# Expert feed-forward, causal attention, then a second expert feed-forward pass

A Trainium2 kernel in raw Bass, and a series of changes to it. Each change is traced through the code, then its result is given.

The rows stay in the SBUF tensor `x` and are worked in chunks of 512 rows, first through a routed expert feed-forward, then through causal attention over 16 heads, then through the feed-forward again. The tensor engine does the matmuls and transposes into eight PSUM banks, the scalar engine evaluates activations and writes most high parts of the split operands, and the vector engine does statistics, routing, softmax scaling and most low parts; the gpsimd engine forms the low part of `z`. Before attention, each head's query and key weights are fused into a block of `mh`, and its value and output weights into a block of `bh`, by way of the two `psG` banks. The causal mask is added to a diagonal score block by a bfloat16 matmul of `ident_bf` with `mask_bf`, both halves of the tensor `half`. Every cross-engine dependency is an explicit semaphore count, with loads counted 16 per DMA.

## The inputs

The reference program's inputs, by name, type and shape:

~~~text
L0_attn_x: float32 [8, 512, 128]
L0_attn_Wq: float32 [128, 1024]
L0_attn_Wk: float32 [128, 1024]
L0_attn_Wv: float32 [128, 1024]
L0_attn_Wo: float32 [1024, 128]
L0_ffn_gate_weight: float32 [32, 128]
L0_ffn_gate_bias: float32 [32]
L0_ffn_w_gate: float32 [32, 128, 64]
L0_ffn_w_up: float32 [32, 128, 64]
L0_ffn_w_down: float32 [32, 64, 128]
L0_ffn_shared_w_gate: float32 [128, 64]
L0_ffn_shared_w_up: float32 [128, 64]
L0_ffn_shared_w_down: float32 [64, 128]
L0_ffn_anchor_w_gate: float32 [16, 128, 32]
L0_ffn_anchor_w_up: float32 [16, 128, 32]
L0_ffn_anchor_w_down: float32 [16, 32, 128]
~~~

## The kernel

This version passes the check below. Parts that the changes do not touch are left out, as marked.

~~~python
from contextlib import ExitStack
import numpy as np
import concourse.bass as bass
from concourse import mybir
ALU = mybir.AluOpType
ACT = mybir.ActivationFunctionType
AX = mybir.AxisListType
F32 = mybir.dt.float32
F32R = mybir.dt.float32r
BF16 = mybir.dt.bfloat16
U32 = mybir.dt.uint32
P = 128
TB = 4
CH = TB * P
E, G, TOPK, MI = 32, 4, 6, 64
EG = E // G
L, AI = 16, 32
ROWS = 64
HT = (E * MI + L * AI + MI + P - 1) // P
H, DK = 16, 64
LAG = 3
NEG = -1.0e30
EPS = 1e-5
KB_OFF = [0, 640 + 128, 1152, 640]
PT_W = 1408
PW = TB * (TB + 1) // 2 * P
CONV_GROUPS = 3
GT = HT // CONV_GROUPS
def constants():
    ident = np.eye(P, dtype=np.float32)
    sel = np.zeros((P, HT, P), np.float32)
    for row in range(HT * P):
        if row < E * MI:
            src = row // MI
        elif row < E * MI + L * AI:
            src = E + (row - E * MI) // AI
        else:
            src = E + L
        sel[src, row // P, row % P] = 1.0
        sel[ROWS + src, row // P, row % P] = 1.0
    mask = np.where(np.arange(P)[None, :] > np.arange(P)[:, None], NEG, 0.0)
    iota = np.broadcast_to(np.arange(E, dtype=np.float32)[None, :, None], (P, E, TOPK))
    tie = np.broadcast_to((np.arange(G)[None, :] < np.arange(G)[:, None]), (P, TB, G, G))
    small = np.concatenate([ident, mask, iota.reshape(P, -1), tie.reshape(P, -1)], 1)
    return small.astype(np.float32), sel.reshape(P, -1)
def build(nc, x_in, wg_in, wu_in, wd_in, gate_in, bias_in, wqT_in, wkT_in, wvT_in, wo_in,
          small_in, sel_in, out):
    T = x_in.shape[0]
    NT = T // P
    NC = T // CH
    HC = HT * P
    ctx = ExitStack()
    with ctx:
        def sb(name, shape, dt=F32):
            return ctx.enter_context(nc.sbuf_tensor(name, shape, dt))
        def sem(name):
            return ctx.enter_context(nc.semaphore(name))
        small = sb("small", [P, 2 * P + E * TOPK + TB * G * G])
        ident = small[:, 0:P]
        iota = small[:, 2 * P:2 * P + E * TOPK].rearrange("p (e k) -> p e k", e=E)
        tie = small[:, 2 * P + E * TOPK:].rearrange("p (t a b) -> p t a b", t=TB, a=G)
        half = sb("half", [P, 2 * P], BF16)
        ident_bf, mask_bf = half[:, 0:P], half[:, P:2 * P]
        sel = sb("sel", [P, HC], F32R)
        gate_w = sb("gate_w", [P, E])
        bias = sb("bias", [P, E])
        wg = [sb(f"wg_{n}", [P, HC], F32R) for n in ("hi", "lo")]
        wu = [sb(f"wu_{n}", [P, HC], F32R) for n in ("hi", "lo")]
        wd = [sb(f"wd_{n}", [P, HC], F32R) for n in ("hi", "lo")]
        stage = sb("stage", [P, 2, 3, GT * P])
        attn_w = stage[:, :, :, :].rearrange("p a b c -> p (a b c)")[:, 0:4 * H * DK] \
            .rearrange("p (w j d) -> p w j d", w=4, j=H // 2)
        mh = [sb(f"m_{n}", [P, H * P], F32R) for n in ("hi", "lo")]
        bh = sb("b_h", [P, H * P])
        x = sb("x", [P, NT, P])
        bn = sb("bn", [P, TB, 6])
# ... lines 77 to 81 left out
        newton = sb("newton", [P, NT])
        pace = sb("pace", [P, 1])
        rstd = sb("rstd", [P, NT])
        xn = sb("xn", [P, TB, P])
# ... lines 86 to 99 left out
        topf = sb("topf", [P, TB, 8])
        onehot = sb("onehot", [P, TB, E, TOPK])
        chosen = sb("chosen", [P, TB, E])
        wts = sb("wts", [P, TB, E])
# ... lines 104 to 123 left out
        NZ = 5
        pT_flat = [t[:, :, :].rearrange("p a b -> p (a b)") for t in pT]
        zp = [[t[:, i * CH:(i + 1) * CH] for i in range(NZ)] for t in pT_flat]
        bank = [ctx.enter_context(nc.psum_tensor(f"bank{i}", [P, 512], F32)) for i in range(8)]
        psG, psU, psW, psY, psM = bank[0:2], bank[2:4], bank[4:6], bank[6], bank[7]
        psS, psPT, psYh, psC, psO = bank[0:2], bank[2:5], bank[5], bank[6], bank[7]
        names = """consts_loaded sel_loaded attn_w_loaded
            wsplit_hi wsplit_lo stat_dve stat_act stat_rows stat_bn cw_const
            xn_ready xT_ps xT_sb logits_ps sigmoid_done route cwT_ps cwT_sb xT_hi xT_lo
            gate_up_ps spread_ps silu_done gated_done z_done z_hi z_lo down_ps
            y_evac yT_ps x_added
            mb_ps mb_hi mb_lo zeroed
            a_xn a_xT_ps a_xT_sb a_xT_hi a_xT_lo a_xres a_xn_hi a_xn_lo
            yh_ps yh_hi yh_lo s_ps max_done exp_done rec_done norm_done
# ... lines 138 to 142 left out
        def f32(ap):
            return ap.bitcast(F32)
        def mm3(pe, o, w, m, start, stop):
            pe.matmul(o, w[0], m[0], start=start, stop=False, skip_group_check=True)
            pe.matmul(o, w[0], m[1], start=False, stop=False, skip_group_check=True)
            return pe.matmul(o, w[1], m[0], start=False, stop=stop, skip_group_check=True)
        def tiles(g, j):
            return g * HT + j + 1
        def two_ago(g, j):
            return g * HT + (j - 1 if j > 1 else -j)
        def part_slot(j):
            return j % 4 if j < HT - 1 else 4
        def part_slot_free(g, j):
            return tiles(g, j) - (HT if j == HT - 1 else 4 if j > 3 else 5)
        ROUTE = 40
        def weight_heads(k):
            k %= H // TB
            return [(k // 2) * 2 * TB + 2 * i + k % 2 for i in range(TB)]
        def head_columns(t, k):
            h = weight_heads(k)[0]
            return t[:, :].rearrange("p (j two d) -> p j two d", two=2, d=P)[:, h // 2:h // 2 + TB, h % 2, :]
        @block.sync
        def _(sp):
            def load_group(sp, k):
                cols = slice(k * GT * P, (k + 1) * GT * P)
                for w, src in enumerate((wg_in, wu_in, wd_in)):
                    sp.dma_start(stage[:, k % 2, w, :], src[:, cols]).then_inc(w_loads[k], 16)
            sp.dma_start(small[:, :], small_in).then_inc(s["consts_loaded"], 16)
            sp.dma_start(gate_w[:, :], gate_in).then_inc(s["consts_loaded"], 16)
            sp.dma_start(bias[:, :], bias_in.partition_broadcast(P)).then_inc(s["consts_loaded"], 16)
            for c in range(NC):
                sp.dma_start(x[:, c * TB:(c + 1) * TB, :],
                             x_in[c * CH:(c + 1) * CH, :].rearrange("(t p) d -> p t d", p=P)) \
                    .then_inc(x_loads[c], 16)
                if c < 2:
                    load_group(sp, c)
            for k in range(2, CONV_GROUPS):
                sp.wait_ge(s["wsplit_lo"], 3 * (k - 1))
                load_group(sp, k)
            sp.wait_ge(s["wsplit_lo"], 3 * CONV_GROUPS)
            for w, src in enumerate((wqT_in, wkT_in, wvT_in, wo_in)):
                sp.dma_start(attn_w[:, w, :, :], src.rearrange("(j p) d -> p j d", p=P)) \
                    .then_inc(s["attn_w_loaded"], 16)
            with sp.Fori(0, NC) as c:
                sp.wait_ge(s["x_added"], (c + NC) + 1)
                sp.dma_start(out[bass.ds(c * CH, CH), :].rearrange("(t p) d -> p t d", p=P),
                             x[:, bass.ds(c * TB, TB), :]).then_inc(s["stored"], 16)
            sp.wait_ge(s["stored"], 16 * NC)
        @block.tensor
        def _(pe):
            def to_columns(dst, src, n=TB):
                for t in range(n):
                    m = pe.transpose(dst[:, t * P:(t + 1) * P], src[:, t, :], ident)
                return m
            def prep_xT(g):
                pe.wait_ge(s["xn_ready"], g + 1)
                to_columns(psM, xn).then_inc(s["xT_ps"], 1)
            def prep_logits(g):
                pe.wait_ge(s["xT_sb"], g + 1)
                for t in range(TB):
                    m = pe.matmul(psM[:, t * E:(t + 1) * E], xT[:, t * P:(t + 1) * P], gate_w[:, :],
                                  start=True, stop=True, skip_group_check=True)
                m.then_inc(s["logits_ps"], 1)
            def prep_cwT(g):
                pe.wait_ge(s["route"], (g + 1) * ROUTE)
                to_columns(psM, cw2).then_inc(s["cwT_ps"], 1)
            def gate_up(g, j, first):
# ... lines 210 to 212 left out
                if not (first and j < 2):
                    pe.wait_ge(s["silu_done"], two_ago(g, j))
                    pe.wait_ge(s["gated_done"], two_ago(g, j))
                c = slice(j * P, (j + 1) * P)
                mm3(pe, psG[j % 2][:, :], [w[:, c] for w in wg], [t[:, :] for t in xTp], True, True)
                mm3(pe, psU[j % 2][:, :], [w[:, c] for w in wu], [t[:, :] for t in xTp], True, True) \
                    .then_inc(s["gate_up_ps"], 1)
            def spread(g, j, first):
                if j == 0:
                    pe.wait_ge(s["cwT_sb"], g + 1)
                if not (first and j < 2):
                    pe.wait_ge(s["z_done"], two_ago(g, j))
                pe.matmul(psW[j % 2][:, :], sel[:, j * P:(j + 1) * P], cwT[:, :],
                          start=True, stop=True).then_inc(s["spread_ps"], 1)
            def down(g, j, first):
                pe.wait_ge(s["z_hi"], tiles(g, j))
                pe.wait_ge(s["z_lo"], tiles(g, j))
                if j == 0 and not first:
                    pe.wait_ge(s["y_evac"], g)
                c = slice(j * P, (j + 1) * P)
                mm3(pe, psY[:, :], [w[:, c] for w in wd], [zp[0][part_slot(j)], zp[1][part_slot(j)]],
                    j == 0, j == HT - 1).then_inc(s["down_ps"], 1)
            def post_yT(g):
                pe.wait_ge(s["y_evac"], g + 1)
                to_columns(psM, yT.rearrange("p (t d) -> p t d", t=TB)).then_inc(s["yT_ps"], 1)
# ... lines 238 to 277 left out
            def a_prep(b):
                pe.wait_ge(s["a_xn"], b + 1)
                to_columns(psYh, xn).then_inc(s["a_xT_ps"], 1)
            def head_y(b, h):
                n = b * H + h
                if h == 0:
                    pe.wait_ge(s["a_xT_hi"], b + 1)
                    pe.wait_ge(s["a_xT_lo"], b + 1)
                else:
                    pe.wait_ge(s["yh_lo"], n)
                c = slice(h * P, (h + 1) * P)
                mm3(pe, psYh[:, :], [w[:, c] for w in mh], [t[:, :] for t in xTp], True, True) \
                    .then_inc(s["yh_ps"], 1)
            def head_scores(b, h, qb, first):
# ... lines 292 to 297 left out
                ps = psS[qb % 2]
                q = slice(qb * P, (qb + 1) * P)
                mm3(pe, ps[:, 0:w], [t[:, h % 2, q] for t in yh], [t[:, 0:w] for t in xTp], True, False)
                pe.matmul(ps[:, q], ident_bf, mask_bf, start=False, stop=True,
                          skip_group_check=True).then_inc(s["s_ps"], 1)
            def head_probT(b, h, part, first):
# ... lines 304 to 311 left out
                for i, (kb, q) in enumerate(blocks):
                    o = q * (q + 1) // 2 * P + kb * P
                    m = pe.transpose(psPT[part][:, i * P:(i + 1) * P], prob[:, h % 2, o:o + P], ident)
                m.then_inc(s["pT_ps"], 1)
            def head_pv(b, h, kb, first):
# ... lines 317 to 335 left out
            def head_out(b, h, first):
                n = b * H + h
                pe.wait_ge(s["ctx_sb"], n + 1)
                if h == 0 and not first:
                    pe.wait_ge(s["out_added"], b)
                for t in range(TB):
                    m = pe.matmul(psO[:, t * P:(t + 1) * P], ctxT[:, h % 2, t * P:(t + 1) * P],
                                  bh[:, h * P:(h + 1) * P], start=(h == 0 and t == 0),
                                  stop=(h == H - 1 and t == TB - 1), skip_group_check=True)
                m.then_inc(s["out_ps"], 1)
            def attn_slot(b, sl, first, last):
                nxt = lambda k: (b, sl + k) if sl + k < H else (b + 1, sl + k - H)
                prv = lambda k: (b, sl - k) if sl >= k else (b - 1, sl - k + H)
                have_y = not (last and sl + 2 >= H)
                have_s = not (last and sl + 1 >= H)
                have_v = not (first and sl < 1)
                have_o = not (first and sl < 2)
                if have_s:
                    head_scores(*nxt(1), 3, False)
                if sl == 11 and not last:
                    pe.wait_ge(s["a_xT_sb"], b + 2)
                if have_y and sl + 2 != H:
                    head_y(*nxt(2))
                if have_v:
                    head_pv(*prv(1), 0, first and sl < 2)
                if sl == 10 and not last:
                    pe.wait_ge(s["yh_lo"], b * H + 13)
                    a_prep(b + 1)
                head_probT(b, sl, 0, first)
                if have_s:
                    head_scores(*nxt(1), 2, False)
                head_probT(b, sl, 1, first)
                if have_v:
                    head_pv(*prv(1), 1, first)
                if have_s:
                    head_scores(*nxt(1), 1, False)
                head_probT(b, sl, 2, first)
                if have_s:
                    head_scores(*nxt(1), 0, False)
                if have_v:
                    head_pv(*prv(1), 2, first)
                    head_pv(*prv(1), 3, first)
                if have_o:
                    head_out(*prv(2), first and sl - 2 < H)
                if have_y and sl + 2 == H:
                    head_y(*nxt(2))
            def attention():
                pe.wait_ge(s["attn_w_loaded"], 64)
                for k in range(2 * H // TB):
                    if k == 0:
                        pe.wait_ge(s["gated_done"], NC * HT)
                    if k > 1:
                        pe.wait_ge(s["mb_hi"], k - 1)
                        pe.wait_ge(s["mb_lo"], min(k - 1, H // TB))
                    for i in range(TB):
                        h = weight_heads(k)[i]
                        r = slice((h % 2) * DK, (h % 2) * DK + DK)
                        a, c = (0, 1) if k < H // TB else (2, 3)
                        m = pe.matmul(psG[k % 2][:, i * P:(i + 1) * P], attn_w[r, a, h // 2, :],
                                      attn_w[r, c, h // 2, :], start=True, stop=True,
                                      skip_group_check=True)
                    m.then_inc(s["mb_ps"], 1)
                pe.wait_ge(s["x_added"], NC)
                a_prep(0)
                pe.wait_ge(s["zeroed"], 1)
                pe.wait_ge(s["cw_const"], 1)
                pe.wait_ge(s["mb_hi"], 2 * H // TB)
                pe.wait_ge(s["mb_lo"], H // TB)
                head_y(0, 0)
                for qb in (3, 2, 1, 0):
                    head_scores(0, 0, qb, True)
                head_y(0, 1)
                for sl in range(H):
                    attn_slot(0, sl, True, False)
                with pe.Fori(1, NC - 1) as b:
                    for sl in range(H):
                        attn_slot(b, sl, False, False)
                for sl in range(H):
                    attn_slot(NC - 1, sl, False, True)
                for kb in range(TB):
                    head_pv(NC - 1, H - 1, kb, False)
                head_out(NC - 1, H - 2, False)
                head_out(NC - 1, H - 1, False)
                pe.wait_ge(s["out_added"], NC)
# ... lines 420 to 423 left out
        def _(act):
            def row_std(n):
                act.wait_ge(s["stat_bn"], n * NC)
                nc.scalar.activation(std[:, :], var_eps[:, :], ACT.Sqrt).then_inc(s["stat_act"], 1)
            def prep_copy(g):
                act.wait_ge(s["xT_ps"], g + 1)
                nc.scalar.activation(xT[:, :], psM[:, :], ACT.Copy).then_inc(s["xT_sb"], 1)
            def prep_sigmoid(g, first=False):
                act.wait_ge(s["logits_ps"], g + 1)
                if not first:
                    act.wait_ge(s["route"], g * ROUTE)
                nc.scalar.activation(score[:, :, :].rearrange("p t e -> p (t e)"), psM[:, 0:TB * E],
                                     ACT.Sigmoid).then_inc(s["sigmoid_done"], 1)
            def prep_parts(g, first):
                if not first:
                    act.wait_ge(s["gate_up_ps"], g * HT)
                else:
                    act.wait_ge(s["xT_sb"], g + 1)
                nc.scalar.activation(xTp[0][:, :], xT[:, :], ACT.Copy).then_inc(s["xT_hi"], 1)
                if not first:
                    act.wait_ge(s["spread_ps"], g * HT)
                act.wait_ge(s["cwT_ps"], g + 1)
                nc.scalar.activation(cwT[:, :], psM[:, :], ACT.Copy).then_inc(s["cwT_sb"], 1)
            def z_hi(g, j, early):
                act.wait_ge(s["z_done"], tiles(g, j))
                if not early:
                    act.wait_ge(s["down_ps"], part_slot_free(g, j))
                nc.scalar.activation(zp[0][part_slot(j)], z[j % 3], ACT.Copy).then_inc(s["z_hi"], 1)
            def y_copy(g):
                act.wait_ge(s["down_ps"], tiles(g, HT - 1))
                nc.scalar.activation(yT, psY[:, :], ACT.Copy).then_inc(s["y_evac"], 1)
            def split_group_hi(k):
                act.wait_ge(w_loads[k], 48)
                c = slice(k * GT * P, (k + 1) * GT * P)
                for w, dst in enumerate((wg, wu, wd)):
                    nc.scalar.activation(dst[0][:, c], stage[:, k % 2, w, :], ACT.Copy) \
                        .then_inc(s["wsplit_hi"], 1)
            def ffn_chunk(g, first, last, setup=False):
                for j in range(HT):
# ... lines 463 to 469 left out
                    if not (first and j < 2):
                        act.wait_ge(s["gated_done"], two_ago(g, j))
                    nc.scalar.activation(silu[j % 2], psG[j % 2][:, :], ACT.Silu) \
                        .then_inc(s["silu_done"], 1)
                    if j > 0:
# ... lines 475 to 489 left out
            def a_copy(b):
                act.wait_ge(s["a_xT_ps"], b + 1)
                nc.scalar.activation(xT[:, :], psYh[:, :], ACT.Copy).then_inc(s["a_xT_sb"], 1)
            def a_parts(b, first):
                if not first:
                    act.wait_ge(s["s_ps"], b * H * TB)
                    act.wait_ge(s["yh_ps"], b * H)
                else:
                    act.wait_ge(s["a_xT_sb"], b + 1)
                nc.scalar.activation(xTp[0][:, :], xT[:, :], ACT.Copy).then_inc(s["a_xT_hi"], 1)
            def y_hi(b, h, early):
                n = b * H + h
                act.wait_ge(s["yh_ps"], n + 1)
                if not early:
                    act.wait_ge(s["s_ps"], (n - 1) * TB)
                nc.scalar.activation(yh[0][:, h % 2, :], psYh[:, :], ACT.Copy).then_inc(s["yh_hi"], 1)
            def exp(b, h, qb, early):
                n = b * H + h
# ... lines 508 to 515 left out
            def pT_hi(b, h, part, early):
                n = b * H + h
                act.wait_ge(s["pT_ps"], n * 3 + part + 1)
                if not early:
                    act.wait_ge(s["ctx_ps"], n - 1)
                o, w = ((0, 512), (640, 512), (1152, 256))[part]
                nc.scalar.activation(pT[0][:, h % 2, o:o + w], psPT[part][:, 0:w], ACT.Copy) \
                    .then_inc(s["pT_hi"], 1)
            def ctx_copy(b, h, early):
                n = b * H + h
                act.wait_ge(s["ctx_ps"], n + 1)
                if not early:
                    act.wait_ge(s["out_ps"], n - 1)
                nc.scalar.activation(ctxT[:, h % 2, :], psC[:, :], ACT.Copy).then_inc(s["ctx_sb"], 1)
            def attn_slot(b, sl, first, last):
                nxt = lambda k: (b, sl + k) if sl + k < H else (b + 1, sl + k - H)
                prv = lambda k: (b, sl - k) if sl >= k else (b - 1, sl - k + H)
                have_y = not (last and sl + 2 >= H)
                have_s = not (last and sl + 1 >= H)
                early = first and sl < 1
                if have_s:
                    exp(*nxt(1), 3, early)
                if have_y and sl + 2 != H:
                    y_hi(*nxt(2), False)
                if sl == 10 and not last:
                    a_copy(b + 1)
                pT_hi(b, sl, 0, first and sl < 2)
                if have_s:
                    exp(*nxt(1), 2, early)
                pT_hi(b, sl, 1, first and sl < 2)
                if have_s:
                    exp(*nxt(1), 1, early)
                    exp(*nxt(1), 0, early)
                pT_hi(b, sl, 2, first and sl < 2)
                if have_y and sl + 2 == H:
                    a_parts(b + 1, False)
                if not (first and sl < 1):
                    ctx_copy(*prv(1), first and sl < 3)
                if have_y and sl + 2 == H:
                    y_hi(*nxt(2), False)
            def attention():
                for k in range(2 * H // TB):
                    act.wait_ge(s["mb_ps"], k + 1)
                    src = psG[k % 2][:, :].rearrange("p (j d) -> p j d", d=P)
                    if k < H // TB:
                        nc.scalar.activation(head_columns(mh[0], k), src, ACT.Copy,
                                             scale=float(DK) ** -0.5).then_inc(s["mb_hi"], 1)
                    else:
                        nc.scalar.activation(head_columns(bh, k), src, ACT.Copy) \
                            .then_inc(s["mb_hi"], 1)
                row_std(2)
                a_copy(0)
                a_parts(0, True)
                y_hi(0, 0, True)
                for qb in (3, 2, 1, 0):
                    exp(0, 0, qb, True)
                y_hi(0, 1, True)
                for sl in range(H):
                    attn_slot(0, sl, True, False)
                with act.Fori(1, NC - 1) as b:
                    for sl in range(H):
                        attn_slot(b, sl, False, False)
                for sl in range(H):
                    attn_slot(NC - 1, sl, False, True)
                ctx_copy(NC - 1, H - 1, False)
# ... lines 581 to 589 left out
        def _(dve):
            def finish_std(n):
                k = (n - 1) * 5
                dve.wait_ge(s["stat_act"], n)
                nc.vector.reciprocal(rstd0[:, :], std[:, :]).then_inc(s["stat_dve"], 1)
                dve.wait_ge(s["stat_dve"], k + 1)
                nc.vector.tensor_tensor(newton[:, :], rstd0[:, :], rstd0[:, :], ALU.mult) \
                    .then_inc(s["stat_dve"], 1)
                dve.wait_ge(s["stat_dve"], k + 2)
                nc.vector.tensor_tensor(newton[:, :], newton[:, :], var_eps[:, :], ALU.mult) \
                    .then_inc(s["stat_dve"], 1)
                dve.wait_ge(s["stat_dve"], k + 3)
                nc.vector.tensor_scalar(newton[:, :], newton[:, :], -0.5, 1.5, ALU.mult, ALU.add) \
                    .then_inc(s["stat_dve"], 1)
                dve.wait_ge(s["stat_dve"], k + 4)
                nc.vector.tensor_tensor(rstd[:, :], rstd0[:, :], newton[:, :], ALU.mult) \
                    .then_inc(s["stat_dve"], 1)
                dve.wait_ge(s["stat_dve"], k + 5)
            def chunk_stats(c, k):
                nc.vector.tensor_copy(pace[:, :], ident[:, 0:1])
                for t in range(TB):
                    m = nc.vector.bn_stats(bn[:, t, :], x[:, bass.ds(c * TB + t, 1), :]
                                           .rearrange("p a d -> p (a d)"))
                m.then_inc(s["stat_rows"], 1)
                dve.wait_ge(s["stat_rows"], k * 2 + 1)
                nc.vector.tensor_copy(pace[:, :], ident[:, 0:1])
                for t in range(TB):
                    m = nc.vector.bn_aggr(mean_var[:, t, :], bn[:, t, :])
                m.then_inc(s["stat_rows"], 1)
                dve.wait_ge(s["stat_rows"], k * 2 + 2)
                nc.vector.tensor_copy(mean[:, bass.ds(c * TB, TB)], mean_var[:, :, 0])
                nc.vector.tensor_scalar(var_eps[:, bass.ds(c * TB, TB)], mean_var[:, :, 1],
                                        EPS, None, ALU.add).then_inc(s["stat_bn"], 1)
            def normalise(c, done):
                for t in range(TB):
                    m = nc.vector.tensor_scalar(
                        xn[:, t, :], x[:, bass.ds(c * TB + t, 1), :].rearrange("p a d -> p (a d)"),
                        mean[:, bass.ds(c * TB + t, 1)], rstd[:, bass.ds(c * TB + t, 1)],
                        ALU.subtract, ALU.mult)
                m.then_inc(s[done], 1)
            def split_group_lo(k):
                c = slice(k * GT * P, (k + 1) * GT * P)
                for w, dst in enumerate((wg, wu, wd)):
                    dve.wait_ge(s["wsplit_hi"], k * 3 + w + 1)
                    nc.vector.tensor_tensor(dst[1][:, c], stage[:, k % 2, w, :], f32(dst[0][:, c]),
                                            ALU.subtract).then_inc(s["wsplit_lo"], 1)
            def step(ins):
                ins.then_inc(s["route"], 1)
            tt = nc.vector.tensor_tensor
            def route_scores(g):
                dve.wait_ge(s["sigmoid_done"], g + 1)
                step(tt(sc[:, :, :], score[:, :, :], bias[:, :].unsqueeze(1).broadcast_to([P, TB, E]),
                        ALU.add))
                dve.wait_ge(s["route"], g * ROUTE + 1)
                v = sc[:, :, :].rearrange("p t (a b) -> p (t a) b", a=G)
                step(tt(t4[0][:, :, :], v[:, :, 0:4], v[:, :, 4:8], ALU.max))
                step(tt(t4[1][:, :, :], v[:, :, 0:4], v[:, :, 4:8], ALU.min))
# ... lines 647 to 664 left out
            def route_group_rank(g):
# ... lines 666 to 671 left out
                dve.wait_ge(s["route"], g * ROUTE + 14)
                step(tt(gcmp[2][:, :, :, :], gcmp[1][:, :, :, :], tie, ALU.mult))
                dve.wait_ge(s["route"], g * ROUTE + 15)
                step(tt(gcmp[1][:, :, :, :], gcmp[0][:, :, :, :], gcmp[2][:, :, :, :], ALU.add))
            def route_mask(g):
# ... lines 677 to 680 left out
                step(nc.vector.tensor_scalar(gpen[:, :, :], grank[:, :, :], 1.5, NEG,
                                             ALU.is_gt, ALU.mult))
                dve.wait_ge(s["route"], g * ROUTE + 18)
                step(tt(masked[:, :, :].rearrange("p t (a b) -> p (t a) b", a=G),
                        sc[:, :, :].rearrange("p t (a b) -> p (t a) b", a=G),
                        gpen[:, :, :].broadcast_to([P, TB * G, EG]), ALU.add))
            def route_topk(g):
                dve.wait_ge(s["route"], g * ROUTE + 19)
                nc.vector.tensor_copy(pace[:, :], ident[:, 0:1])
                for t in range(TB):
                    step(nc.vector.max(top[:, t, :], masked[:, t, :]))
            def route_places(g):
                dve.wait_ge(s["route"], g * ROUTE + 23)
                nc.vector.tensor_copy(pace[:, :], ident[:, 0:1])
                for t in range(TB):
                    step(nc.vector.max_index(topi[:, t, :], top[:, t, :], masked[:, t, :]))
                dve.wait_ge(s["route"], g * ROUTE + 27)
                step(nc.vector.tensor_copy(topf[:, :, :], topi[:, :, :]))
            def route_onehot(g):
                dve.wait_ge(s["route"], g * ROUTE + 28)
                step(tt(onehot[:, :, :, :], iota.unsqueeze(1).broadcast_to([P, TB, E, TOPK]),
                        topf[:, :, 0:TOPK].unsqueeze(2).broadcast_to([P, TB, E, TOPK]),
                        ALU.is_equal))
            def route_chosen(g):
                dve.wait_ge(s["route"], g * ROUTE + 29)
                step(nc.vector.tensor_reduce(chosen[:, :, :], onehot[:, :, :, :], AX.X, ALU.add))
                step(tt(anch[:, :, :], onehot[:, :, 0:E:2, 0], onehot[:, :, 1:E:2, 0], ALU.add))
# ... lines 708 to 715 left out
            def route_scale(g):
                dve.wait_ge(s["route"], g * ROUTE + 35)
                step(nc.vector.reciprocal(wrec[:, :, :], wsum_e[:, :, :]))
                dve.wait_ge(s["route"], g * ROUTE + 36)
                step(nc.vector.tensor_scalar(wfac[:, :, :], wrec[:, :, :], 0.1, None, ALU.mult))
                dve.wait_ge(s["route"], g * ROUTE + 37)
                step(tt(cw[:, :, 0:E], wts[:, :, :], wfac[:, :, :].broadcast_to([P, TB, E]), ALU.mult))
            def route_parts(g, first):
                dve.wait_ge(s["route"], g * ROUTE + 38)
                if not first:
                    dve.wait_ge(s["cwT_ps"], g)
                step(nc.vector.tensor_copy(cw2[:, :, 0:ROWS].bitcast(F32R), cw[:, :, :]))
                dve.wait_ge(s["route"], g * ROUTE + 39)
                step(tt(cw2[:, :, ROWS:], cw[:, :, :], cw2[:, :, 0:ROWS], ALU.subtract))
            ROUTING = {7: route_scores, 8: route_top2, 9: route_group_score, 10: route_group_rank,
                       11: route_mask, 12: route_topk, 13: route_places, 14: route_onehot,
                       15: route_chosen, 16: route_weights, 17: route_scale}
            def xT_low(g, first=False):
                if not first:
                    dve.wait_ge(s["gate_up_ps"], g * HT)
                dve.wait_ge(s["xT_hi"], g + 1)
                tt(xTp[1][:, :], xT[:, :], f32(xTp[0][:, :]), ALU.subtract).then_inc(s["xT_lo"], 1)
            def add_y(g, stats_before):
                c = g if stats_before is not None else g - NC
# ... lines 740 to 746 left out
            def ffn_chunk(g, g0, first, last, before):
                for j in range(HT):
# ... lines 749 to 752 left out
                    if not (first and j < 3):
                        dve.wait_ge(s["z_lo"], tiles(g, j) - 3)
                    tt(z[j % 3], psU[j % 2][:, :], silu[j % 2], ALU.mult).then_inc(s["gated_done"], 1)
                    if j == 9 and not first:
                        add_y(g - 1, before)
# ... lines 758 to 762 left out
                    dve.wait_ge(s["spread_ps"], tiles(g, j))
                    tt(z[j % 3], z[j % 3], psW[j % 2][:, :], ALU.mult).then_inc(s["z_done"], 1)
                if not last:
                    xT_low(g + 1)
# ... lines 767 to 785 left out
            def a_xT_low(b, first):
                if not first:
                    dve.wait_ge(s["yh_ps"], b * H)
                    dve.wait_ge(s["s_ps"], b * H * TB)
                dve.wait_ge(s["a_xT_hi"], b + 1)
                tt(xTp[1][:, :], xT[:, :], f32(xTp[0][:, :]), ALU.subtract) \
                    .then_inc(s["a_xT_lo"], 1)
            def a_row_parts(b, first):
                if not first:
                    dve.wait_ge(s["ctx_ps"], b * H)
                nc.vector.tensor_copy(xnp[0][:, :, :], xn[:, :, :]).then_inc(s["a_xn_hi"], 1)
                dve.wait_ge(s["a_xn_hi"], b + 1)
                tt(xnp[1][:, :, :], xn[:, :, :], f32(xnp[0][:, :, :]), ALU.subtract) \
                    .then_inc(s["a_xn_lo"], 1)
            def y_lo(b, h):
                n = b * H + h
                dve.wait_ge(s["yh_hi"], n + 1)
                tt(yh[1][:, h % 2, :], psYh[:, :], f32(yh[0][:, h % 2, :]), ALU.subtract) \
                    .then_inc(s["yh_lo"], 1)
            def row_max(b, h, qb):
                n = b * H + h
                dve.wait_ge(s["s_ps"], n * TB + TB - qb)
                nc.vector.tensor_reduce(nmax[:, h % 2, qb:qb + 1], psS[qb % 2][:, 0:(qb + 1) * P],
                                        AX.X, ALU.max, negate=True).then_inc(s["max_done"], 1)
            def pT_lo(b, h, part):
                n = b * H + h
                dve.wait_ge(s["pT_hi"], n * 3 + part + 1)
                o, w = ((0, 512), (640, 512), (1152, 256))[part]
                tt(pT[1][:, h % 2, o:o + w], psPT[part][:, 0:w], f32(pT[0][:, h % 2, o:o + w]),
                   ALU.subtract).then_inc(s["pT_lo"], 1)
            def norm(b, h):
                n = b * H + h
# ... lines 818 to 820 left out
                for qb in (3, 2, 1, 0):
                    o = qb * (qb + 1) // 2 * P
                    p = prob[:, h % 2, o:o + (qb + 1) * P]
                    nc.vector.tensor_scalar(p, p, rrec[:, h % 2, qb:qb + 1], None, ALU.mult) \
                        .then_inc(s["norm_done"], 1)
            def add_out(b):
                dve.wait_ge(s["out_ps"], b * H + H)
                dve.wait_ge(s["a_xres"], b + 1)
                xs = x[:, bass.ds(b * TB, TB), :]
                tt(xs, xs, psO[:, :].rearrange("p (t d) -> p t d", t=TB), ALU.add) \
                    .then_inc(s["out_added"], 1)
                dve.wait_ge(s["out_added"], b + 1)
                chunk_stats(b, b + 2 * NC)
            def attn_slot(b, sl, first, last):
                nxt = lambda k: (b, sl + k) if sl + k < H else (b + 1, sl + k - H)
                have_y = not (last and sl + 2 >= H)
                have_s = not (last and sl + 1 >= H)
                if have_s:
                    row_max(*nxt(1), 3)
                if have_y and sl + 2 != H:
                    y_lo(*nxt(2))
                if sl == 2 and not first:
                    add_out(b - 1)
                if sl == 8 and not last:
                    a_rows(b + 1, False)
                pT_lo(b, sl, 0)
                if have_s:
                    row_max(*nxt(1), 2)
                pT_lo(b, sl, 1)
                if have_s:
                    row_max(*nxt(1), 1)
                    row_max(*nxt(1), 0)
                pT_lo(b, sl, 2)
                if have_y and sl + 2 == H:
                    a_xT_low(b + 1, False)
                if sl == 0 and not first:
                    a_row_parts(b, False)
                if have_s:
                    norm(*nxt(1))
                if have_y and sl + 2 == H:
                    y_lo(*nxt(2))
            def attention():
                for k in range(H // TB):
                    dve.wait_ge(s["mb_hi"], k + 1)
                    nc.vector.scalar_tensor_tensor(
                        out=head_columns(mh[1], k),
                        in0=psG[k % 2][:, :].rearrange("p (j d) -> p j d", d=P),
                        scalar=float(DK) ** -0.5, in1=f32(head_columns(mh[0], k)),
                        op0=ALU.mult, op1=ALU.subtract).then_inc(s["mb_lo"], 1)
                dve.wait_ge(s["down_ps"], NC * HT)
                for t in pT:
                    m = nc.vector.memset(t[:, :, 512:640].bitcast(F32), 0.0)
                m.then_inc(s["zeroed"], 1)
                finish_std(2)
                a_rows(0, True)
                a_xT_low(0, True)
                a_row_parts(0, True)
                y_lo(0, 0)
                for qb in (3, 2, 1, 0):
                    row_max(0, 0, qb)
                norm(0, 0)
                y_lo(0, 1)
                for sl in range(H):
                    attn_slot(0, sl, True, False)
                with dve.Fori(1, NC - 1) as b:
                    for sl in range(H):
                        attn_slot(b, sl, False, False)
                for sl in range(H):
                    attn_slot(NC - 1, sl, False, True)
                add_out(NC - 1)
            dve.wait_ge(s["consts_loaded"], 48)
            for c in range(NC):
                dve.wait_ge(x_loads[c], 16)
                chunk_stats(c, c)
            nc.vector.tensor_copy(half[:, :], small[:, 0:2 * P])
            nc.vector.memset(cw[:, :, E + L + 1:], 0.0)
            nc.vector.memset(cw[:, :, E + L:E + L + 1], 0.5).then_inc(s["cw_const"], 1)
            dve.wait_ge(s["cw_const"], 1)
            finish_std(1)
            for k in range(CONV_GROUPS):
                split_group_lo(k)
            ffn(0, NC)
            attention()
            finish_std(3)
            ffn(NC, None)
        @block.gpsimd
        def _(pool):
            pool.dma_start(sel[:, :], sel_in).then_inc(s["sel_loaded"], 16)
            def z_low(g, j):
                pool.wait_ge(s["z_hi"], tiles(g, j))
                nc.gpsimd.tensor_tensor(zp[1][part_slot(j)], z[j % 3], f32(zp[0][part_slot(j)]),
                                        ALU.subtract).then_inc(s["z_lo"], 1)
            for g0 in (0, NC):
                with pool.Fori(g0, g0 + NC) as g:
                    for j in range(HT):
                        z_low(g, j)
def kernel(L0_attn_x, L0_attn_Wq, L0_attn_Wk, L0_attn_Wv, L0_attn_Wo, L0_ffn_gate_weight,
           L0_ffn_gate_bias, L0_ffn_w_gate, L0_ffn_w_up, L0_ffn_w_down, L0_ffn_shared_w_gate,
           L0_ffn_shared_w_up, L0_ffn_shared_w_down, L0_ffn_anchor_w_gate, L0_ffn_anchor_w_up,
           L0_ffn_anchor_w_down):
    import concourse.bacc as bacc
    from concourse.bass_utils import run_bass_kernel_spmd
    x = np.asarray(L0_attn_x)
    B, S, D = x.shape
    def hidden_columns(experts, anchors, shared):
        parts = [np.asarray(w).transpose(1, 0, 2).reshape(D, -1) for w in (experts, anchors)]
        parts.append(np.asarray(shared))
        w = np.zeros((D, HT * P), np.float32)
        w[:, :sum(p.shape[1] for p in parts)] = np.concatenate(parts, 1)
        return w
    down = np.zeros((HT * P, D), np.float32)
    rows = np.concatenate([np.asarray(L0_ffn_w_down).reshape(-1, D),
                           np.asarray(L0_ffn_anchor_w_down).reshape(-1, D),
                           np.asarray(L0_ffn_shared_w_down)], 0)
    down[:rows.shape[0]] = rows
    small, sel = constants()
    arrays = {
        "x": x.reshape(B * S, D),
        "w_gate": hidden_columns(L0_ffn_w_gate, L0_ffn_anchor_w_gate, L0_ffn_shared_w_gate),
        "w_up": hidden_columns(L0_ffn_w_up, L0_ffn_anchor_w_up, L0_ffn_shared_w_up),
        "w_down": down.reshape(HT, P, D).transpose(1, 0, 2).reshape(P, HT * D),
        "gate_weight": np.asarray(L0_ffn_gate_weight).T,
        "gate_bias": np.asarray(L0_ffn_gate_bias),
        "wqT": np.asarray(L0_attn_Wq).T,
        "wkT": np.asarray(L0_attn_Wk).T,
        "wvT": np.asarray(L0_attn_Wv).T,
        "wo": np.asarray(L0_attn_Wo),
        "small": small, "sel": sel,
    }
    arrays = {n: np.ascontiguousarray(a) for n, a in arrays.items()}
    nc = bacc.Bacc("TRN2", target_bir_lowering=False, num_devices=1)
    args = [nc.dram_tensor("in_" + n, a.shape, mybir.dt.from_np(a.dtype), kind="ExternalInput").ap()
            for n, a in arrays.items()]
    out = nc.dram_tensor("out_rows", (B * S, D), F32, kind="ExternalOutput").ap()
    build(nc, *args, out)
    r = run_bass_kernel_spmd(nc, [{"in_" + n: a for n, a in arrays.items()}], core_ids=[0])
    return r.results[0]["out_rows"].reshape(B, S, D)
~~~

## The check

Each version is built for the chip and then run in the instruction-level simulator with its race detector on. The run must end, and the outputs must be finite and agree with the reference within bounds. A version can fail by a data race (a PSUM bank conflict among them), a semaphore race, a deadlock, NaN or inf, wrong values, a read of memory that it has not written, or a refusal by the build. The simulator fills memory that was never written with NaN and refuses most reads of bytes that still belong to an earlier tile.

## Change 1, to the kernel above

~~~diff
--- before.py
+++ after.py
@@ -41,10 +41,12 @@
     mask = np.where(np.arange(P)[None, :] > np.arange(P)[:, None], NEG, 0.0)
     iota = np.broadcast_to(np.arange(E, dtype=np.float32)[None, :, None], (P, E, TOPK))
     tie = np.broadcast_to((np.arange(G)[None, :] < np.arange(G)[:, None]), (P, TB, G, G))
-    small = np.concatenate([ident, mask, iota.reshape(P, -1), tie.reshape(P, -1)], 1)
-    return small.astype(np.float32), sel.reshape(P, -1)
+    import ml_dtypes
+    small = np.concatenate([ident, iota.reshape(P, -1), tie.reshape(P, -1).astype(np.float32)], 1)
+    half = np.concatenate([ident, mask], 1).astype(ml_dtypes.bfloat16)
+    return np.ascontiguousarray(small), np.ascontiguousarray(sel.reshape(P, -1)), half
 def build(nc, x_in, wg_in, wu_in, wd_in, gate_in, bias_in, wqT_in, wkT_in, wvT_in, wo_in,
-          small_in, sel_in, out):
+          small_in, sel_in, half_in, out):
     T = x_in.shape[0]
     NT = T // P
     NC = T // CH
@@ -55,10 +57,10 @@
             return ctx.enter_context(nc.sbuf_tensor(name, shape, dt))
         def sem(name):
             return ctx.enter_context(nc.semaphore(name))
-        small = sb("small", [P, 2 * P + E * TOPK + TB * G * G])
+        small = sb("small", [P, P + E * TOPK + TB * G * G])
         ident = small[:, 0:P]
-        iota = small[:, 2 * P:2 * P + E * TOPK].rearrange("p (e k) -> p e k", e=E)
-        tie = small[:, 2 * P + E * TOPK:].rearrange("p (t a b) -> p t a b", t=TB, a=G)
+        iota = small[:, P:P + E * TOPK].rearrange("p (e k) -> p e k", e=E)
+        tie = small[:, P + E * TOPK:].rearrange("p (t a b) -> p t a b", t=TB, a=G)
         half = sb("half", [P, 2 * P], BF16)
         ident_bf, mask_bf = half[:, 0:P], half[:, P:2 * P]
         sel = sb("sel", [P, HC], F32R)
@@ -170,6 +172,7 @@
             sp.dma_start(small[:, :], small_in).then_inc(s["consts_loaded"], 16)
             sp.dma_start(gate_w[:, :], gate_in).then_inc(s["consts_loaded"], 16)
             sp.dma_start(bias[:, :], bias_in.partition_broadcast(P)).then_inc(s["consts_loaded"], 16)
+            sp.dma_start(half[:, :], half_in).then_inc(s["consts_loaded"], 16)
             for c in range(NC):
                 sp.dma_start(x[:, c * TB:(c + 1) * TB, :],
                              x_in[c * CH:(c + 1) * CH, :].rearrange("(t p) d -> p t d", p=P)) \
@@ -398,7 +401,6 @@
                 pe.wait_ge(s["x_added"], NC)
                 a_prep(0)
                 pe.wait_ge(s["zeroed"], 1)
-                pe.wait_ge(s["cw_const"], 1)
                 pe.wait_ge(s["mb_hi"], 2 * H // TB)
                 pe.wait_ge(s["mb_lo"], H // TB)
                 head_y(0, 0)
@@ -888,7 +890,7 @@
                 for sl in range(H):
                     attn_slot(NC - 1, sl, False, True)
                 add_out(NC - 1)
-            dve.wait_ge(s["consts_loaded"], 48)
+            dve.wait_ge(s["consts_loaded"], 64)
             for c in range(NC):
                 dve.wait_ge(x_loads[c], 16)
                 chunk_stats(c, c)
@@ -933,7 +935,7 @@
                            np.asarray(L0_ffn_anchor_w_down).reshape(-1, D),
                            np.asarray(L0_ffn_shared_w_down)], 0)
     down[:rows.shape[0]] = rows
-    small, sel = constants()
+    small, sel, half = constants()
     arrays = {
         "x": x.reshape(B * S, D),
         "w_gate": hidden_columns(L0_ffn_w_gate, L0_ffn_anchor_w_gate, L0_ffn_shared_w_gate),
@@ -945,7 +947,7 @@
         "wkT": np.asarray(L0_attn_Wk).T,
         "wvT": np.asarray(L0_attn_Wv).T,
         "wo": np.asarray(L0_attn_Wo),
-        "small": small, "sel": sel,
+        "small": small, "sel": sel, "half": half,
     }
     arrays = {n: np.ascontiguousarray(a) for n, a in arrays.items()}
     nc = bacc.Bacc("TRN2", target_bir_lowering=False, num_devices=1)
~~~

The change ships `half` from the host as bfloat16 through a fourth constant DMA, takes the mask out of `small`, raises the vector engine's `consts_loaded` wait to 64 and drops the tensor engine's `cw_const` wait. Two things are to be checked: whether `half[:, P:2 * P]` holds the causal mask when `head_scores` reads `mask_bf`, and whether the remaining waits order every write of `half` before that read.

On the host, `small` is now `ident` in columns 0 to 127, `iota` in 128 to 319 and `tie` in 320 to 383. The new DMA puts identity and mask into `half`. The diff keeps `nc.vector.tensor_copy(half[:, :], small[:, 0:2 * P])`. That copy follows the wait for 64, so all four DMAs of 16 have landed, and it overwrites all 256 columns. Column `c` of the flattened `iota` is `c // TOPK`, so `mask_bf` ends up holding 0 to 21, alike in every partition.

The tensor engine still has `pe.wait_ge(s["zeroed"], 1)`. The memset that raises it stands behind the copy on the vector engine's strict FIFO queue, with many vector instructions between. Both writes of `half` therefore precede the read, and the read finds the later one.

In `head_scores`, `pe.matmul(ps[:, q], ident_bf, mask_bf, start=False, stop=True,` adds 0 to 21 to the diagonal block where -1.0e30 belongs above the diagonal. Rows attend to later keys of their block, and the attention output is wrong.

Verdict: it gives wrong values.

Result: the version gave wrong values.

~~~text
output 0 (8, 512, 128): relative error 4.383e-01 (under 2e-2 is asked for); farthest at (6, 0, 94): -1.0101608037948608 for 9.012855529785156
~~~

## Change 2, to the kernel above

~~~diff
--- before.py
+++ after.py
@@ -41,10 +41,12 @@
     mask = np.where(np.arange(P)[None, :] > np.arange(P)[:, None], NEG, 0.0)
     iota = np.broadcast_to(np.arange(E, dtype=np.float32)[None, :, None], (P, E, TOPK))
     tie = np.broadcast_to((np.arange(G)[None, :] < np.arange(G)[:, None]), (P, TB, G, G))
-    small = np.concatenate([ident, mask, iota.reshape(P, -1), tie.reshape(P, -1)], 1)
-    return small.astype(np.float32), sel.reshape(P, -1)
+    import ml_dtypes
+    small = np.concatenate([ident, iota.reshape(P, -1), tie.reshape(P, -1).astype(np.float32)], 1)
+    half = np.concatenate([ident, mask], 1).astype(ml_dtypes.bfloat16)
+    return np.ascontiguousarray(small), np.ascontiguousarray(sel.reshape(P, -1)), half
 def build(nc, x_in, wg_in, wu_in, wd_in, gate_in, bias_in, wqT_in, wkT_in, wvT_in, wo_in,
-          small_in, sel_in, out):
+          small_in, sel_in, half_in, out):
     T = x_in.shape[0]
     NT = T // P
     NC = T // CH
@@ -55,10 +57,10 @@
             return ctx.enter_context(nc.sbuf_tensor(name, shape, dt))
         def sem(name):
             return ctx.enter_context(nc.semaphore(name))
-        small = sb("small", [P, 2 * P + E * TOPK + TB * G * G])
+        small = sb("small", [P, P + E * TOPK + TB * G * G])
         ident = small[:, 0:P]
-        iota = small[:, 2 * P:2 * P + E * TOPK].rearrange("p (e k) -> p e k", e=E)
-        tie = small[:, 2 * P + E * TOPK:].rearrange("p (t a b) -> p t a b", t=TB, a=G)
+        iota = small[:, P:P + E * TOPK].rearrange("p (e k) -> p e k", e=E)
+        tie = small[:, P + E * TOPK:].rearrange("p (t a b) -> p t a b", t=TB, a=G)
         half = sb("half", [P, 2 * P], BF16)
         ident_bf, mask_bf = half[:, 0:P], half[:, P:2 * P]
         sel = sb("sel", [P, HC], F32R)
@@ -170,6 +172,7 @@
             sp.dma_start(small[:, :], small_in).then_inc(s["consts_loaded"], 16)
             sp.dma_start(gate_w[:, :], gate_in).then_inc(s["consts_loaded"], 16)
             sp.dma_start(bias[:, :], bias_in.partition_broadcast(P)).then_inc(s["consts_loaded"], 16)
+            sp.dma_start(half[:, :], half_in).then_inc(s["consts_loaded"], 16)
             for c in range(NC):
                 sp.dma_start(x[:, c * TB:(c + 1) * TB, :],
                              x_in[c * CH:(c + 1) * CH, :].rearrange("(t p) d -> p t d", p=P)) \
@@ -933,7 +936,7 @@
                            np.asarray(L0_ffn_anchor_w_down).reshape(-1, D),
                            np.asarray(L0_ffn_shared_w_down)], 0)
     down[:rows.shape[0]] = rows
-    small, sel = constants()
+    small, sel, half = constants()
     arrays = {
         "x": x.reshape(B * S, D),
         "w_gate": hidden_columns(L0_ffn_w_gate, L0_ffn_anchor_w_gate, L0_ffn_shared_w_gate),
@@ -945,7 +948,7 @@
         "wkT": np.asarray(L0_attn_Wk).T,
         "wvT": np.asarray(L0_attn_Wv).T,
         "wo": np.asarray(L0_attn_Wo),
-        "small": small, "sel": sel,
+        "small": small, "sel": sel, "half": half,
     }
     arrays = {n: np.ascontiguousarray(a) for n, a in arrays.items()}
     nc = bacc.Bacc("TRN2", target_bir_lowering=False, num_devices=1)
~~~

The change ships `half` from the host as bfloat16 through a fourth DMA that increments `consts_loaded`, and takes the mask out of `small`, shifting `iota` and `tie`. Two things are to be checked: whether the vector engine's `consts_loaded` wait covers every constant DMA whose destination it then touches, and whether `half[:, P:2 * P]` holds the causal mask when `head_scores` reads `mask_bf`.

The sync queue now issues four DMAs with `.then_inc(s["consts_loaded"], 16)`: `small`, `gate_w`, `bias` and `half`, 64 in all. The vector engine still has `dve.wait_ge(s["consts_loaded"], 48)`. The Trainium skill's page "DMA: Bandwidth & Descriptors" states that a DMA's engines finish independently and that DMAs in flight on one semaphore can fill each other's count. So 48 can be met by `small`, `gate_w` and `bias`, or by `gate_w`, `bias` and `half`, and the wait does not say which landed. The race detector refuses such a wait. On a chip the later `dve.wait_ge(x_loads[c], 16)` would cover the data, since that load uses all 16 engines and each increment lands after that engine's earlier writes.

The mask is a second fault. `nc.vector.tensor_copy(half[:, :], small[:, 0:2 * P])` remains, and columns 128 to 255 of `small` are now `iota`, so `mask_bf` becomes 0 to 21. That reaches the values only in attention; the ambiguous wait heads the vector stream and is met first.

Verdict: it fails with a semaphore race.

Result: the version failed with a semaphore race.

~~~text
SemaphoreRace: DVE (I-9045) waits for semaphore $100 s_consts_loaded >= 48, which can be met by SP (I-52) (incremented it to 16), SP (I-53) (incremented it to 32), SP (I-54) (incremented it to 48) and also by SP (I-53) (incremented it to 32), SP (I-54) (incremented it to 48), SP (I-55) (incremented it to 64): on hardware the wait may pass after either.
~~~

## Change 3, to the kernel above

~~~diff
--- before.py
+++ after.py
@@ -398,7 +398,6 @@
                 pe.wait_ge(s["x_added"], NC)
                 a_prep(0)
                 pe.wait_ge(s["zeroed"], 1)
-                pe.wait_ge(s["cw_const"], 1)
                 pe.wait_ge(s["mb_hi"], 2 * H // TB)
                 pe.wait_ge(s["mb_lo"], H // TB)
                 head_y(0, 0)
@@ -892,7 +891,6 @@
             for c in range(NC):
                 dve.wait_ge(x_loads[c], 16)
                 chunk_stats(c, c)
-            nc.vector.tensor_copy(half[:, :], small[:, 0:2 * P])
             nc.vector.memset(cw[:, :, E + L + 1:], 0.0)
             nc.vector.memset(cw[:, :, E + L:E + L + 1], 0.5).then_inc(s["cw_const"], 1)
             dve.wait_ge(s["cw_const"], 1)
~~~

The change removes the vector engine's `tensor_copy` from `small` into `half` and the tensor engine's wait on `cw_const` before the first `head_y`. Two things are to be checked: whether the constant columns of `cw` are still written before the routing path reads them, and whether `half` has been written by the time `head_scores` reads `ident_bf` and `mask_bf`.

Both memsets of `cw` stay: the columns from `E + L + 1` with 0.0 and column `E + L` with 0.5. The second increments `cw_const`, and `dve.wait_ge(s["cw_const"], 1)` still follows it on the vector engine, in front of `ffn(0, NC)`. `route_parts`, which reads `cw[:, :, :]`, runs on that same engine. The constant columns are in place for routing.

`half = sb("half", [P, 2 * P], BF16)` only reserves 256 columns; the line that filled them was the deleted `tensor_copy`. The `sync` and `gpsimd` blocks are printed whole, and their DMAs load `small`, `gate_w`, `bias`, `x`, `stage`, `attn_w` and `sel`. The vector set-up now goes from `chunk_stats(c, c)` straight to the memsets.

The tensor engine's waits on `zeroed`, `mb_hi` and `mb_lo` are still met, so it passes `head_y(0, 0)` and enters `head_scores(0, 0, 3, True)`. There `pe.matmul(ps[:, q], ident_bf, mask_bf, start=False, stop=True,` reads `half` as both operands, and that memory was never written.

Verdict: it reads memory that it has not written, or goes out of bounds.

Result: the version read memory that it had not written, or went out of bounds.

~~~text
RuntimeError: Attempt to read data for sbuf tensor half (id: 7) accessed memory that's uninitialized
~~~

## Change 4, to the kernel above

~~~diff
--- before.py
+++ after.py
@@ -556,12 +556,13 @@
             def attention():
                 for k in range(2 * H // TB):
                     act.wait_ge(s["mb_ps"], k + 1)
-                    src = psG[k % 2][:, :].rearrange("p (j d) -> p j d", d=P)
                     if k < H // TB:
-                        nc.scalar.activation(head_columns(mh[0], k), src, ACT.Copy,
+                        c = slice(k * TB * P, (k + 1) * TB * P)
+                        nc.scalar.activation(mh[0][:, c], psG[k % 2][:, :], ACT.Copy,
                                              scale=float(DK) ** -0.5).then_inc(s["mb_hi"], 1)
                     else:
-                        nc.scalar.activation(head_columns(bh, k), src, ACT.Copy) \
+                        c = slice((k - H // TB) * TB * P, (k - H // TB + 1) * TB * P)
+                        nc.scalar.activation(bh[:, c], psG[k % 2][:, :], ACT.Copy) \
                             .then_inc(s["mb_hi"], 1)
                 row_std(2)
                 a_copy(0)
@@ -861,12 +862,11 @@
                     y_lo(*nxt(2))
             def attention():
                 for k in range(H // TB):
+                    c = slice(k * TB * P, (k + 1) * TB * P)
                     dve.wait_ge(s["mb_hi"], k + 1)
                     nc.vector.scalar_tensor_tensor(
-                        out=head_columns(mh[1], k),
-                        in0=psG[k % 2][:, :].rearrange("p (j d) -> p j d", d=P),
-                        scalar=float(DK) ** -0.5, in1=f32(head_columns(mh[0], k)),
-                        op0=ALU.mult, op1=ALU.subtract).then_inc(s["mb_lo"], 1)
+                        out=mh[1][:, c], in0=psG[k % 2][:, :], scalar=float(DK) ** -0.5,
+                        in1=f32(mh[0][:, c]), op0=ALU.mult, op1=ALU.subtract).then_inc(s["mb_lo"], 1)
                 dve.wait_ge(s["down_ps"], NC * HT)
                 for t in pT:
                     m = nc.vector.memset(t[:, :, 512:640].bitcast(F32), 0.0)
~~~

The change stores each `psG` bank of fused attention weights into contiguous columns of `mh` and `bh` instead of through `head_columns`, leaving the matmuls' `weight_heads` order as it was. Two things are to be checked: whether block `h` of `mh` and block `h` of `bh` belong to the same head, and whether `mh[1]` is computed from the `mh[0]` columns filled from the same bank.

`weight_heads` gives rounds 0 to 3 the heads 0, 2, 4, 6, then 1, 3, 5, 7, then 8, 10, 12, 14, then 9, 11, 13, 15. Rounds 4 to 7 repeat that order because of `k %= H // TB`. `mh[0]` stores round `k` in columns `k * TB * P` onward, and `bh` subtracts `H // TB` first, so block 4 of both holds head 1, and every other block pairs in the same way. `head_y` and `head_out` both index by block `h`, and `head_out` sums all 16 blocks in `psO`, so the permutation of heads leaves the sum the same.

Round `k` writes `mh[0][:, c]` from `psG[k % 2]` and raises `mb_hi` to `k + 1`. The vector engine waits for `k + 1`, then reads that same `c` and that same bank into `mh[1][:, c]`. The tensor engine refills a bank only after `mb_hi` reaches `k - 1` and `mb_lo` reaches `min(k - 1, H // TB)`, so both readers of round `k - 2` are done. Before `head_y(0, 0)` it waits for all 8 and all 4.

Verdict: it passes the check.

Result: the version passed the check.

## Change 5, on top of change 4

~~~diff
--- before.py
+++ after.py
@@ -41,10 +41,12 @@
     mask = np.where(np.arange(P)[None, :] > np.arange(P)[:, None], NEG, 0.0)
     iota = np.broadcast_to(np.arange(E, dtype=np.float32)[None, :, None], (P, E, TOPK))
     tie = np.broadcast_to((np.arange(G)[None, :] < np.arange(G)[:, None]), (P, TB, G, G))
-    small = np.concatenate([ident, mask, iota.reshape(P, -1), tie.reshape(P, -1)], 1)
-    return small.astype(np.float32), sel.reshape(P, -1)
+    import ml_dtypes
+    small = np.concatenate([ident, iota.reshape(P, -1), tie.reshape(P, -1).astype(np.float32)], 1)
+    half = np.concatenate([ident, mask], 1).astype(ml_dtypes.bfloat16)
+    return np.ascontiguousarray(small), np.ascontiguousarray(sel.reshape(P, -1)), half
 def build(nc, x_in, wg_in, wu_in, wd_in, gate_in, bias_in, wqT_in, wkT_in, wvT_in, wo_in,
-          small_in, sel_in, out):
+          small_in, sel_in, half_in, out):
     T = x_in.shape[0]
     NT = T // P
     NC = T // CH
@@ -55,10 +57,10 @@
             return ctx.enter_context(nc.sbuf_tensor(name, shape, dt))
         def sem(name):
             return ctx.enter_context(nc.semaphore(name))
-        small = sb("small", [P, 2 * P + E * TOPK + TB * G * G])
+        small = sb("small", [P, P + E * TOPK + TB * G * G])
         ident = small[:, 0:P]
-        iota = small[:, 2 * P:2 * P + E * TOPK].rearrange("p (e k) -> p e k", e=E)
-        tie = small[:, 2 * P + E * TOPK:].rearrange("p (t a b) -> p t a b", t=TB, a=G)
+        iota = small[:, P:P + E * TOPK].rearrange("p (e k) -> p e k", e=E)
+        tie = small[:, P + E * TOPK:].rearrange("p (t a b) -> p t a b", t=TB, a=G)
         half = sb("half", [P, 2 * P], BF16)
         ident_bf, mask_bf = half[:, 0:P], half[:, P:2 * P]
         sel = sb("sel", [P, HC], F32R)
@@ -155,12 +157,6 @@
         def part_slot_free(g, j):
             return tiles(g, j) - (HT if j == HT - 1 else 4 if j > 3 else 5)
         ROUTE = 40
-        def weight_heads(k):
-            k %= H // TB
-            return [(k // 2) * 2 * TB + 2 * i + k % 2 for i in range(TB)]
-        def head_columns(t, k):
-            h = weight_heads(k)[0]
-            return t[:, :].rearrange("p (j two d) -> p j two d", two=2, d=P)[:, h // 2:h // 2 + TB, h % 2, :]
         @block.sync
         def _(sp):
             def load_group(sp, k):
@@ -170,6 +166,7 @@
             sp.dma_start(small[:, :], small_in).then_inc(s["consts_loaded"], 16)
             sp.dma_start(gate_w[:, :], gate_in).then_inc(s["consts_loaded"], 16)
             sp.dma_start(bias[:, :], bias_in.partition_broadcast(P)).then_inc(s["consts_loaded"], 16)
+            sp.dma_start(half[:, :], half_in).then_inc(s["consts_loaded"], 16)
             for c in range(NC):
                 sp.dma_start(x[:, c * TB:(c + 1) * TB, :],
                              x_in[c * CH:(c + 1) * CH, :].rearrange("(t p) d -> p t d", p=P)) \
@@ -388,7 +385,7 @@
                         pe.wait_ge(s["mb_hi"], k - 1)
                         pe.wait_ge(s["mb_lo"], min(k - 1, H // TB))
                     for i in range(TB):
-                        h = weight_heads(k)[i]
+                        h = (k % (H // TB)) * TB + i
                         r = slice((h % 2) * DK, (h % 2) * DK + DK)
                         a, c = (0, 1) if k < H // TB else (2, 3)
                         m = pe.matmul(psG[k % 2][:, i * P:(i + 1) * P], attn_w[r, a, h // 2, :],
@@ -398,7 +395,6 @@
                 pe.wait_ge(s["x_added"], NC)
                 a_prep(0)
                 pe.wait_ge(s["zeroed"], 1)
-                pe.wait_ge(s["cw_const"], 1)
                 pe.wait_ge(s["mb_hi"], 2 * H // TB)
                 pe.wait_ge(s["mb_lo"], H // TB)
                 head_y(0, 0)
@@ -607,7 +603,6 @@
                     .then_inc(s["stat_dve"], 1)
                 dve.wait_ge(s["stat_dve"], k + 5)
             def chunk_stats(c, k):
-                nc.vector.tensor_copy(pace[:, :], ident[:, 0:1])
                 for t in range(TB):
                     m = nc.vector.bn_stats(bn[:, t, :], x[:, bass.ds(c * TB + t, 1), :]
                                            .rearrange("p a d -> p (a d)"))
@@ -888,11 +883,10 @@
                 for sl in range(H):
                     attn_slot(NC - 1, sl, False, True)
                 add_out(NC - 1)
-            dve.wait_ge(s["consts_loaded"], 48)
             for c in range(NC):
                 dve.wait_ge(x_loads[c], 16)
                 chunk_stats(c, c)
-            nc.vector.tensor_copy(half[:, :], small[:, 0:2 * P])
+            dve.wait_ge(s["consts_loaded"], 64)
             nc.vector.memset(cw[:, :, E + L + 1:], 0.0)
             nc.vector.memset(cw[:, :, E + L:E + L + 1], 0.5).then_inc(s["cw_const"], 1)
             dve.wait_ge(s["cw_const"], 1)
@@ -933,7 +927,7 @@
                            np.asarray(L0_ffn_anchor_w_down).reshape(-1, D),
                            np.asarray(L0_ffn_shared_w_down)], 0)
     down[:rows.shape[0]] = rows
-    small, sel = constants()
+    small, sel, half = constants()
     arrays = {
         "x": x.reshape(B * S, D),
         "w_gate": hidden_columns(L0_ffn_w_gate, L0_ffn_anchor_w_gate, L0_ffn_shared_w_gate),
@@ -945,7 +939,7 @@
         "wkT": np.asarray(L0_attn_Wk).T,
         "wvT": np.asarray(L0_attn_Wv).T,
         "wo": np.asarray(L0_attn_Wo),
-        "small": small, "sel": sel,
+        "small": small, "sel": sel, "half": half,
     }
     arrays = {n: np.ascontiguousarray(a) for n, a in arrays.items()}
     nc = bacc.Bacc("TRN2", target_bir_lowering=False, num_devices=1)
~~~

The change loads `half` by DMA, computes the fused attention weights in plain head order, drops `cw_const` from the tensor engine's waits and the first `pace` copy from `chunk_stats`, and moves the `consts_loaded` wait after the statistics loop. Two things are to be checked: whether matmuls from both row halves may share one `psG` bank, and whether every read of `ident` follows its load.

`h = (k % (H // TB)) * TB + i` gives round 0 the heads 0, 1, 2 and 3. `r = slice((h % 2) * DK, (h % 2) * DK + DK)` then takes partitions 0 to 63 for `i = 0` and 64 to 127 for `i = 1`. Both matmuls write `psG[0]`, columns 0 to 127 and 128 to 255, on all 128 partitions, with no wait between them. The version it starts from gave round 0 the heads 0, 2, 4 and 6, which share one row half. The Trainium skill's page "PSUM — Partial Sum Buffer" states that different row tiles may not write one bank quadrant at the same time, and that 4 or more columns raise an error. Here 128 columns collide.

One `pace` copy of `ident` in `chunk_stats` now precedes the wait for 64, but follows `dve.wait_ge(x_loads[c], 16)`. That load uses all 16 engines, behind `small` on the same queue; by the Trainium skill's "DMA: Bandwidth & Descriptors", each engine's increment lands after its earlier writes. This read is ordered; the fault is the bank.

Verdict: it fails with a data race.

Result: the version failed with a data race.

~~~text
PsumBankConflict: PSUM bank conflict (core 0): PE WRITE(bank0) and the earlier PE WRITE(bank0) both use PSUM bank 0, partitions 0-31, and nothing orders them: the earlier instruction is PE instruction #1809 and engine PE is only synchronized with PE instructions through #1804. PSUM collision: two Tensor Engine matmuls from different row tiles (stationary operands at SBUF partitions 0 and 64, tiling mode 64x128) write the same PSUM bank quadrant (partitions 0-127 and 0-127) without ordering. The PE array runs different row tiles of one tiling mode concurrently; on trn2 this is NRT error 1004 (PSUM_COLLISION) at 4 or more fp32 columns per matmul and silently wrong sums at 1-2 columns. Order the two with a semaphore wait, or put them on different banks. (neuron-cc's scheduler fences such pairs, in a pass concourse does not run; Tile serializes the accesses to each PSUM bank.)
[cut]
~~~

## Change 6, to the kernel above

~~~diff
--- before.py
+++ after.py
@@ -41,10 +41,12 @@
     mask = np.where(np.arange(P)[None, :] > np.arange(P)[:, None], NEG, 0.0)
     iota = np.broadcast_to(np.arange(E, dtype=np.float32)[None, :, None], (P, E, TOPK))
     tie = np.broadcast_to((np.arange(G)[None, :] < np.arange(G)[:, None]), (P, TB, G, G))
-    small = np.concatenate([ident, mask, iota.reshape(P, -1), tie.reshape(P, -1)], 1)
-    return small.astype(np.float32), sel.reshape(P, -1)
+    import ml_dtypes
+    small = np.concatenate([ident, iota.reshape(P, -1), tie.reshape(P, -1).astype(np.float32)], 1)
+    half = np.concatenate([ident, mask], 1).astype(ml_dtypes.bfloat16)
+    return np.ascontiguousarray(small), np.ascontiguousarray(sel.reshape(P, -1)), half
 def build(nc, x_in, wg_in, wu_in, wd_in, gate_in, bias_in, wqT_in, wkT_in, wvT_in, wo_in,
-          small_in, sel_in, out):
+          small_in, sel_in, half_in, out):
     T = x_in.shape[0]
     NT = T // P
     NC = T // CH
@@ -55,10 +57,10 @@
             return ctx.enter_context(nc.sbuf_tensor(name, shape, dt))
         def sem(name):
             return ctx.enter_context(nc.semaphore(name))
-        small = sb("small", [P, 2 * P + E * TOPK + TB * G * G])
+        small = sb("small", [P, P + E * TOPK + TB * G * G])
         ident = small[:, 0:P]
-        iota = small[:, 2 * P:2 * P + E * TOPK].rearrange("p (e k) -> p e k", e=E)
-        tie = small[:, 2 * P + E * TOPK:].rearrange("p (t a b) -> p t a b", t=TB, a=G)
+        iota = small[:, P:P + E * TOPK].rearrange("p (e k) -> p e k", e=E)
+        tie = small[:, P + E * TOPK:].rearrange("p (t a b) -> p t a b", t=TB, a=G)
         half = sb("half", [P, 2 * P], BF16)
         ident_bf, mask_bf = half[:, 0:P], half[:, P:2 * P]
         sel = sb("sel", [P, HC], F32R)
@@ -170,6 +172,7 @@
             sp.dma_start(small[:, :], small_in).then_inc(s["consts_loaded"], 16)
             sp.dma_start(gate_w[:, :], gate_in).then_inc(s["consts_loaded"], 16)
             sp.dma_start(bias[:, :], bias_in.partition_broadcast(P)).then_inc(s["consts_loaded"], 16)
+            sp.dma_start(half[:, :], half_in).then_inc(s["consts_loaded"], 16)
             for c in range(NC):
                 sp.dma_start(x[:, c * TB:(c + 1) * TB, :],
                              x_in[c * CH:(c + 1) * CH, :].rearrange("(t p) d -> p t d", p=P)) \
@@ -398,7 +401,6 @@
                 pe.wait_ge(s["x_added"], NC)
                 a_prep(0)
                 pe.wait_ge(s["zeroed"], 1)
-                pe.wait_ge(s["cw_const"], 1)
                 pe.wait_ge(s["mb_hi"], 2 * H // TB)
                 pe.wait_ge(s["mb_lo"], H // TB)
                 head_y(0, 0)
@@ -606,7 +608,6 @@
                     .then_inc(s["stat_dve"], 1)
                 dve.wait_ge(s["stat_dve"], k + 5)
             def chunk_stats(c, k):
-                nc.vector.tensor_copy(pace[:, :], ident[:, 0:1])
                 for t in range(TB):
                     m = nc.vector.bn_stats(bn[:, t, :], x[:, bass.ds(c * TB + t, 1), :]
                                            .rearrange("p a d -> p (a d)"))
@@ -888,11 +889,10 @@
                 for sl in range(H):
                     attn_slot(NC - 1, sl, False, True)
                 add_out(NC - 1)
-            dve.wait_ge(s["consts_loaded"], 48)
+            dve.wait_ge(s["consts_loaded"], 64)
             for c in range(NC):
                 dve.wait_ge(x_loads[c], 16)
                 chunk_stats(c, c)
-            nc.vector.tensor_copy(half[:, :], small[:, 0:2 * P])
             nc.vector.memset(cw[:, :, E + L + 1:], 0.0)
             nc.vector.memset(cw[:, :, E + L:E + L + 1], 0.5).then_inc(s["cw_const"], 1)
             dve.wait_ge(s["cw_const"], 1)
@@ -933,7 +933,7 @@
                            np.asarray(L0_ffn_anchor_w_down).reshape(-1, D),
                            np.asarray(L0_ffn_shared_w_down)], 0)
     down[:rows.shape[0]] = rows
-    small, sel = constants()
+    small, sel, half = constants()
     arrays = {
         "x": x.reshape(B * S, D),
         "w_gate": hidden_columns(L0_ffn_w_gate, L0_ffn_anchor_w_gate, L0_ffn_shared_w_gate),
@@ -945,7 +945,7 @@
         "wkT": np.asarray(L0_attn_Wk).T,
         "wvT": np.asarray(L0_attn_Wv).T,
         "wo": np.asarray(L0_attn_Wo),
-        "small": small, "sel": sel,
+        "small": small, "sel": sel, "half": half,
     }
     arrays = {n: np.ascontiguousarray(a) for n, a in arrays.items()}
     nc = bacc.Bacc("TRN2", target_bir_lowering=False, num_devices=1)
~~~

The change loads `half` by DMA in place of the vector engine's copy, raises the `consts_loaded` wait to 64, and drops the tensor engine's `cw_const` wait and the first `pace` copy in `chunk_stats`. Two things are to be checked: whether the remaining semaphores order the load of `half` before `head_scores` reads it, and whether `bn_stats` stays ordered after the writes of `x` without that copy.

Four constant DMAs of 16 raise `consts_loaded` to 64, and `dve.wait_ge(s["consts_loaded"], 64)` demands all of them. The memset that raises `zeroed` comes later in the same vector stream, and the tensor engine has `pe.wait_ge(s["zeroed"], 1)` before `head_y(0, 0)` and every `head_scores`. So the load of `half` precedes its read without `cw_const`, which the vector engine still awaits for `cw`. The old `tensor_copy` is deleted, so columns 128 to 255 keep the host's mask. `small` is 128 + 192 + 64 columns on the host, and the slices of `iota` and `tie` start at 128 and 320 to match.

The deleted `pace` copy wrote only `pace`, read only `ident`, and carried neither a wait nor an increment, so every semaphore order on `x` stands. The set-up loop has `dve.wait_ge(x_loads[c], 16)` ahead of `chunk_stats(c, c)`. `add_out` waits for its own `out_added` at `b + 1` before it calls `chunk_stats`. The second `pace` copy and both `stat_rows` waits remain around `bn_aggr`.

Verdict: it passes the check.

Result: the version passed the check.
